# A change to a kernel

A Trainium2 kernel in Tile for eight cores. Each change is traced through the code before it is run; then its result is given, and at the end why.

## The inputs

From the reference program:

~~~python
kernel_name = 'mk_adj_resnorm_d1_adj_r2_d9d0b1'
_drawn_inputs = setup_float32
def setup_float32(seed: int=0):
    np.random.seed(seed)
    _w = jnp.asarray
    def _rec_inputs():
        import jax
        import jax.numpy as jnp
        _gk = jax.random.key(0)
        x = -0.0005207 + 1.001 * jax.random.normal(jax.random.fold_in(_gk, 1), (8192, 128), jnp.float32)
        _a = jax.random.bernoulli(jax.random.fold_in(_gk, 2), 0.000488281, (8192, 8192))
        _a = jnp.logical_or(_a, jnp.swapaxes(_a, -1, -2))
        _a = jnp.logical_or(_a, jnp.eye(8192, dtype=bool))
        _af = _a.astype(jnp.float32)
        adj = _af
        return (x, adj)
    x, adj = _rec_inputs()
    def _L0_gnn_setup():
        import jax, jax.numpy as jnp
        import numpy as np
        NEG_INF = -9000000000000000.0
        NEG_SLOPE = 0.2
        key = jax.random.key(0)
        k1, k2, k3, k4 = jax.random.split(key, 4)
        N, d_in, d_out = (4096, 128, 128)
        x = jax.random.normal(k1, (N, d_in), dtype=jnp.float32)
        adj = jax.random.randint(k2, (N, N), 0, 2).astype(jnp.float32)
        W = jax.random.normal(k3, (d_in, d_out), dtype=jnp.float32) * (1.0 / np.sqrt(d_in))
        a = jax.random.normal(k4, (2 * d_out,), dtype=jnp.float32) * (1.0 / np.sqrt(2 * d_out))
        return {'x': x, 'adj': adj, 'W': W, 'a': a}
    _L0_gnn_all = _L0_gnn_setup()
    _L0_gnn_in = {k: v for k, v in _L0_gnn_all.items() if k in ('W', 'a')}
    del _L0_gnn_all
    return {'x': x, 'adj': adj, 'L0_gnn_W': _L0_gnn_in['W'], 'L0_gnn_a': _L0_gnn_in['a']}
def setup_float32(seed=0):
    import zlib
    import numpy as np
    out = dict(_drawn_inputs(seed))
    spreads = {}
    factors = {}
    for name, (base, spread) in spreads.items():
        noise = np.random.default_rng([zlib.crc32(name.encode()), seed]).standard_normal(out[name].shape)
        drawn = base * np.exp(spread * noise) if base else spread * noise
        out[name] = jnp.asarray(drawn.astype(out[name].dtype))
    for name, factor in factors.items():
        out[name] = (out[name] * factor).astype(out[name].dtype)
    return out
def setup_inputs():
    return {k: jnp.asarray(v).astype(jnp.bfloat16) for k, v in setup_float32(0).items()}
~~~

## The kernel

This version passes the check below.

~~~python
from concourse import bass, mybir
from concourse.libnrt import PhysicalAddress, get_dma_mask_from_physical, logical_to_physical_core_id
BF = mybir.dt.bfloat16
F32 = mybir.dt.float32
Alu = mybir.AluOpType
Act = mybir.ActivationFunctionType
AX = mybir.AxisListType
ENG = mybir.EngineType
D = 128
R = 1024
RT = R // 128
U = 32
NP = 4
PC = 2
NO = RT // PC
LIM = 40.0
LOGK = -40.0
RCLAMP = 2.718281828 ** (0.8 * LIM + 0.5 + LOGK)
def input_shard_spec():
    return {"adj": (("core_a", "core_b", "hbm"), None), "x": (("core_a", "core_b", "hbm"), None)}
def kernel(tc, ins, outs):
    nc = tc.nc
    x, adj, W, a = ins["x"], ins["adj"], ins["L0_gnn_W"], ins["L0_gnn_a"]
    out = outs[0]
    SYNC = mybir.DependencyInfo(mybir.DependencyClass.Sync, mybir.DependencyReason.DATA)
    POOL_UNITS = {u for u in range(U - 4) if u % 10 in (1, 3, 5, 7)}
    NBUF = 20
    with (
        tc.sbuf_pool(name="const", bufs=1) as cp,
        tc.sbuf_pool(name="adjp", bufs=NBUF) as ap_,
        tc.sbuf_pool(name="work", bufs=3) as wp,
        tc.psum_pool(name="psum", bufs=1) as pp,
        tc.manual_schedule(),
    ):
        def const(name, shape, dtype=F32):
            return cp.tile(shape, dtype, name=name)
        x_own = const("x_own", [128, RT, D], BF)
        w_sb = const("w_sb", [128, D], BF)
        a_sb = const("a_sb", [128, 2, D], BF)
        ident = const("ident", [128, 128], BF)
        ident_f = const("ident_f", [128, 128])
        zero = const("zero", [128, 512], BF)
        mhalf = const("mhalf", [128, PC])
        logk = const("logk", [128, 1])
        prod = const("prod", [128, 2, D])
        wa = const("wa", [128, 2])
        wa4 = const("wa4", [128, 4], BF)
        wlo = const("wlo", [128, 2])
        wsb = const("wsb", [128, 2, 128], BF)
        wmean = const("wmean", [128, 1])
        wc = const("wc", [128, D], BF)
        xT = const("xT", [128, 2, 2, 64, 4], BF)
        xTn = xT[:].rearrange("d a h q t -> d (a h q t)").rearrange("d (n m) -> d n m", n=RT)
        xTo = xT[:].rearrange("d a h q t -> d a t (h q)")
        xw_own = const("xw_own", [128, RT, D], BF)
        xw = const("xw", [128, NP, 8, 2, D], BF)
        t_own = const("t_own", [128, RT])
        c_own = const("c_own", [128, RT])
        tcol = const("tcol", [128, 8, RT])
        s_own = const("s_own", [128, RT])
        ts0 = const("ts0", [128, RT, 4])
        rb = const("rb", [128, 2, 2, 256], BF)
        b_col = const("b_col", [128, 8, RT])
        adjd = const("adjd", [128, RT], BF)
        ro = const("ro", [128, RT])
        bo = const("bo", [128, RT])
        nod = const("nod", [128, RT])
        dfix = const("dfix", [128, RT])
        dg = const("dg", [128, RT, 128], BF)
        rec = const("rec", [128, D + 1])
        every = const("every", [128, 8, RT, D], BF)
        y_all = const("y_all", [128, RT, D], BF)
        xc = const("xc", [128, RT, D])
        xs = const("xs", [128, RT])
        xm = const("xm", [128, RT])
        zs = const("zs", [128, RT, 2, 64])
        v = const("v", [128, RT, D])
        vj = const("vj", [128, PC, D], BF)
        ss = const("ss", [128, RT])
        rstd = const("rstd", [128, RT])
        rs = const("rs", [128, RT])
        nc.sync.dma_start(out=x_own[:].rearrange("p (a t) d -> p a t d", a=2), in_=x[:, :].rearrange("(a p t) d -> p a t d", a=2, t=4))
        nc.scalar.dma_start(out=w_sb[:], in_=W[:, :])
        nc.sync.dma_start(out=a_sb[:], in_=a[:].rearrange("(o k d) -> o k d", o=1, k=2).to_broadcast([128, 2, D]))
        adj_v = adj[:, :].rearrange("(a p t) (r k j) -> p a t k r j", a=2, t=4, r=8, k=NP)
        adj_t = []
        def load_adj(after=None):
            u = len(adj_t)
            at = ap_.tile([128, 4, 2, 256], BF, name="at")
            k, r = u % 16 // 4, u % 4 * 2
            ld = nc.sync.dma_start(out=at[:], in_=adj_v[:, u // 16, :, k, r:r + 2, :])
            if after is not None:
                tc.add_manual_dep(ld.ins, after.ins.name, SYNC, reason="behind the exchange")
            adj_t.append(at)
        for _ in range(3):
            load_adj()
        pid = nc.sync.partition_id()
        nc.gpsimd.memset(ident[:], 1.0)
        nc.gpsimd.affine_select(out=ident[:], in_=ident[:], pattern=[[-1, 128]], compare_op=Alu.is_equal,
                                fill=0.0, base=0, channel_multiplier=1)
        nc.vector.memset(zero[:], 0.0)
        nc.vector.memset(logk[:], LOGK)
        nc.vector.memset(mhalf[:], -0.5)
        nc.vector.tensor_copy(ident_f[:], ident[:])
        zT = pp.tile([128, 2, 512], F32, name="zT")
        sc = zT[:, 0, 0:RT * 4].rearrange("p (n k) -> p n k", k=4)
        for _ in range(6):
            nc.tensor.matmul(zT[:, 1, :], zero[:, 0:128], zero[:], start=True, stop=True)
        nc.vector.tensor_tensor(prod[:], a_sb[:], w_sb[:].rearrange("p (o d) -> p o d", o=1).to_broadcast([128, 2, D]),
                                Alu.mult)
        nc.vector.tensor_reduce(out=wa[:], in_=prod[:], axis=AX.X, op=Alu.add)
        nc.vector.tensor_copy(wa4[:, 0:2], wa[:])
        nc.vector.tensor_tensor(wlo[:], wa[:], wa4[:, 0:2], Alu.subtract)
        nc.vector.tensor_copy(wa4[:, 2:4], wlo[:])
        pt = pp.tile([128, 2, 8, 128], BF, name="pta", bufs=3)
        for h in range(2):
            for k in range(4):
                nc.tensor.transpose(pt[:, h, k, :], x_own[:, h * 4 + k, :], ident[:])
        nc.vector.tensor_copy(xTo[:, 0], pt[:, 0, 0:4])
        nc.scalar.copy(xTo[:, 1], pt[:, 1, 0:4])
        for n in range(RT):
            nc.tensor.matmul(sc[:, n, :], xTn[:, n], wa4[:], start=True, stop=True)
        for k in range(2):
            nc.vector.tensor_scalar(wsb[:, k, :], zero[:, 0:128], wa4[:, 2 * k:2 * k + 1], None, Alu.add)
        nc.vector.tensor_reduce(out=wmean[:], in_=w_sb[:], axis=AX.X, op=Alu.add)
        nc.vector.tensor_copy(ts0[:], sc)
        t_inst = nc.vector.tensor_tensor(t_own[:], ts0[:, :, 1], ts0[:, :, 3], Alu.add)
        nc.vector.tensor_scalar(wmean[:], wmean[:], -1.0 / D, None, Alu.mult)
        nc.vector.tensor_scalar(wc[:], w_sb[:], wmean[:], None, Alu.add)
        nc.scalar.activation(c_own[:], t_own[:], Act.Exp, scale=0.2)
        sbc = pp.tile([128, 2, 512], F32, name="pta", bufs=3)
        for al in range(2):
            for h in range(2):
                for k in range(2):
                    nc.tensor.matmul(sbc[:, al, h * 256:(h + 1) * 256], wsb[:, k, :],
                                     xT[:, al, h].rearrange("d q t -> d t q"),
                                     start=k == 0, stop=k == 1)
        pw = pp.tile([128, 2, 4, D], F32, name="pta", bufs=3)
        for n in range(RT):
            nc.tensor.matmul(pw[:, n // 4, n % 4, :], xTn[:, n], wc[:], start=True, stop=True)
        nc.vector.tensor_copy(xw_own[:, :, D - 1], c_own[:])
        def evac_xw(n):
            src, dst, c = pw[:, n // 4, n % 4, 0:D - 1], xw_own[:, n, 0:D - 1], c_own[:, n:n + 1]
            if n % 2:
                return nc.vector.tensor_scalar(dst, src, c, None, Alu.mult)
            return nc.scalar.activation(dst, src, Act.Copy, scale=c)
        evac_xw(0)
        e_inst = evac_xw(1)
        ccm = tc.collective(replica_groups=[list(range(8))], shared_outs=[tcol[:], xw[:], every[:]], sems=1 + NP + NO)
        cc = ccm.__enter__()
        inc = cc.remote_dma_broadcast_einops(tcol[:], t_own[:], remote_sem=cc.sems[0], repeat="R p f -> S p R f")
        def send_xw(k):
            inc = cc.remote_dma_broadcast_einops(
                xw[:, k].rearrange("p r e d -> p r (e d)"), xw_own[:, 2 * k:2 * k + 2, :].rearrange("p n d -> p (n d)"),
                remote_sem=cc.sems[1 + k], repeat="R p f -> S p R f")
            cc.wait_inc(cc.sems[1 + k], inc, acquire=[xw[:, k]])
        send_xw(0)
        cc.wait_inc(cc.sems[0], inc, acquire=[tcol[:]])
        for al in range(2):
            rba = rb[:, al].rearrange("p h f -> p (h f)")
            nc.scalar.activation(rba, sbc[:, al, :], Act.Exp, bias=logk[:], scale=-0.8)
            nc.vector.tensor_scalar(rba, rba, RCLAMP, None, Alu.min)
            if al == 0:
                nc.scalar.activation(b_col[:], tcol[:], Act.Exp, bias=logk[:], scale=0.8)
        for n in range(2, RT):
            evac_xw(n)
        nc.gpsimd.tensor_copy(rec[:, 0:D - 1], ident_f[:, 0:D - 1])
        nc.gpsimd.tensor_scalar(rec[:, D - 1:D], ident_f[:, D - 1:D], 1.0, None, Alu.subtract)
        nc.gpsimd.tensor_copy(rec[:, D:D + 1], ident_f[:, D - 1:D])
        jobs = [
            lambda: nc.vector.tensor_tensor(s_own[:], ts0[:, :, 0], ts0[:, :, 2], Alu.add),
            lambda: nc.scalar.activation(ro[:], s_own[:], Act.Exp, bias=logk[:], scale=-0.8),
            lambda: nc.scalar.activation(bo[:], t_own[:], Act.Exp, bias=logk[:], scale=0.8),
            lambda: nc.vector.tensor_scalar(ro[:], ro[:], RCLAMP, None, Alu.min),
            lambda: nc.vector.tensor_scalar(nod[:], adjd[:], 0.0, None, Alu.is_le),
            lambda: nc.vector.tensor_tensor(bo[:], bo[:], ro[:], Alu.max),
            lambda: nc.vector.tensor_tensor(dfix[:], bo[:], nod[:], Alu.mult),
        ]
        for n in range(RT):
            jobs.append(lambda n=n: nc.scalar.activation(dg[:, n, :], ident[:], Act.Copy, scale=dfix[:, n:n + 1]))
        for t in range(RT):
            jobs.append(lambda t=t: nc.scalar.activation(xc[:, t, :], x_own[:, t, :], Act.Copy, accum_out=xs[:, t:t + 1]))
        jobs.append(lambda: nc.scalar.mul(xm[:], xs[:], -1.0 / D))
        for t in range(RT):
            jobs.append(lambda t=t: nc.scalar.activation(xc[:, t, :], x_own[:, t, :], Act.Identity, bias=xm[:, t:t + 1]))
        pts, pTs, gts = {}, {}, {}
        def tile_of(u, e):
            return u % 16 // 4, u % 4 * 2 + e // 2, e % 2
        def stage_tr(u):
            at = adj_t[u]
            pt = pp.tile([128, 2, 4, 4, 64], BF, name="pta", bufs=3)
            for e in range(4):
                for t in range(4):
                    for h in range(2):
                        q = slice(h * 64, (h + 1) * 64)
                        nc.tensor.transpose(pt[:, h, e, t, :], at[q, t, e // 2, e % 2 * 128:e % 2 * 128 + 128], ident[q, q])
            pts[u] = pt
        def stage_g(u):
            gt = wp.tile([128, 2, 4, 256], BF, name="gt", bufs=4)
            for e in range(4):
                k, r, e2 = tile_of(u, e)
                n = 2 * k + e2
                nc.vector.tensor_scalar(gt[:, :, e, :], rb[:, u // 16], b_col[:, r, n:n + 1], None, Alu.max)
            gts[u] = gt
        def stage_ew(u):
            pT = wp.tile([128, 2, 4, 256], BF, name="pT", bufs=8)
            f = lambda ap: ap.rearrange("p h e r -> p (h e r)")
            pin = pts[u][:].rearrange("p h e t q -> p (h e t q)")
            if u in POOL_UNITS:
                av = wp.tile([128, 2048], BF, name="av", bufs=2)
                nc.scalar.activation(av[:], pin, Act.Sign)
                last = nc.gpsimd.tensor_tensor(f(pT[:]), av[:], f(gts[u][:]), Alu.mult)
            else:
                last = nc.vector.tensor_tensor(f(pT[:]), pin, f(gts[u][:]), Alu.min)
            pTs[u] = pT
            return last
        done = [0, 0]
        def stage_mm(u):
            al = u // 16
            for e in range(4):
                k, r, e2 = tile_of(u, e)
                nc.tensor.matmul(zT[:, al, :], xw[:, k, r, e2, :], pTs[u][:, :, e, :],
                                 start=(not done[al] and e == 0), stop=(done[al] == 15 and e == 3))
            done[al] += 1
            if done[al] == (12 if al == 0 else 4):
                for n in range(4 * al, 4 * al + 4):
                    h, q0 = n % 4 // 2, n % 2 * 32
                    z = zT[:, al, h * 256:(h + 1) * 256].rearrange("d (t q) -> d t q", q=64)
                    nc.tensor.matmul(
                        z[:, :, q0:q0 + 32], xw_own[:, n, :], dg[:, n, :].rearrange("k (q t) -> k t q", t=4),
                        start=False, stop=False, skip_group_check=True)
        out_v = out[:, :].rearrange("(r a p t) d -> p a r t d", r=8, a=2, t=4)
        def evac_z(al):
            t4 = slice(al * 4, al * 4 + 4)
            zv = zT[:, al, :].rearrange("p (h t q) -> p h t q", h=2, q=64)
            nc.scalar.copy(zs[:, t4, 0, :], zv[:, 0])
            nc.vector.tensor_copy(zs[:, t4, 1, :], zv[:, 1])
        def residual(c):
            ph = pp.tile([128, PC, 512], F32, name="pta", bufs=3)
            for k in range(PC):
                t = c * PC + k
                nc.tensor.matmul(ph[:, k, 0:D + 1], zs[:, t, :, :].rearrange("p h q -> p (h q)"), rec[:], start=True, stop=True)
            nc.vector.reciprocal(rs[:, c * PC:(c + 1) * PC], ph[:, :, D])
            for k in range(PC):
                t = c * PC + k
                nc.vector.scalar_tensor_tensor(v[:, t, :], ph[:, k, 0:D], rs[:, t:t + 1], xc[:, t, :], Alu.mult, Alu.add)
                nc.scalar.activation(vj[:, k, :], v[:, t, :], Act.Square, accum_out=ss[:, t:t + 1])
        def finish(c):
            ts_ = slice(c * PC, (c + 1) * PC)
            nc.gpsimd.tensor_scalar(rstd[:, ts_], ss[:, ts_], 1.0 / D, 1e-5, Alu.mult, Alu.add)
            nc.gpsimd.tensor_tensor(rstd[:, ts_], rstd[:, ts_], mhalf[:], Alu.pow)
            for k in range(PC):
                t = c * PC + k
                nc.vector.tensor_scalar(y_all[:, t, :], v[:, t, :], rstd[:, t:t + 1], None, Alu.mult)
        def to_rank0(cs):
            for arm in tc.SwitchCoreId([ENG.Pool, ENG.SP]):
                rank = arm.logical % 8
                first = arm.logical - rank
                node = arm.node_id_4
                dst = logical_to_physical_core_id(first, node)
                for c in cs:
                    ts_ = slice(c * PC, (c + 1) * PC)
                    al, t0 = c * PC // 4, c * PC % 4
                    sem = cc.sems[1 + NP + c]
                    if rank:
                        pa = PhysicalAddress.from_phys(dst, node_id=node)
                        cc.remote_dma(every[:, rank, ts_, :], y_all[:, ts_, :], remote_sem=sem, pid=pa.pnc, routing_id=pa.rid,
                                      dma_engine_mask=get_dma_mask_from_physical(int(arm) % 128, dst))
                    else:
                        inc = sum(bin(get_dma_mask_from_physical(logical_to_physical_core_id(first + r, node), dst)).count("1")
                                  for r in range(1, 8))
                        cc.wait_inc(sem, inc, acquire=[every[:, 1:8, ts_, :]])
                        nc.sync.dma_start(out=out_v[:, al, 0, t0:t0 + PC, :], in_=y_all[:, ts_, :])
                        nc.sync.dma_start(out=out_v[:, al, 1:8, t0:t0 + PC, :], in_=every[:, 1:8, ts_, :])
        load_adj(after=e_inst)
        nc.sync.dma_start(
            out=adjd[:], in_=adj[:, :].flatten()[bass.ds(pid * R, R, 8 * R + 1)].rearrange("(n p) -> p n", n=RT))
        for _ in range(2):
            load_adj()
        pieces = {1: 1, 3: 2, 5: 3}
        half = [lambda: evac_z(0), lambda: residual(0), lambda: residual(1), lambda: finish(0), lambda: finish(1)]
        sched = {}
        for u in range(U):
            sched.setdefault(u // 2 + (3 if u in POOL_UNITS else 1), []).append(u)
        for b in range(U // 2 + 3):
            us = [u for u in (2 * b, 2 * b + 1) if u < U]
            for u in us:
                stage_tr(u)
            for u in sorted(us, key=lambda u: u not in POOL_UNITS):
                stage_g(u)
            for u in sorted(us, key=lambda u: u not in POOL_UNITS):
                last = stage_ew(u)
                if u in pieces:
                    send_xw(pieces[u])
                    if u != 1:
                        load_adj(after=last)
                elif u == 0:
                    load_adj(after=last)
            while len(adj_t) < min(U, [10, 14, U][min(b, 2)], 2 * b + 2 + NBUF):
                load_adj()
            if b >= 2:
                for _ in range(min(3, len(jobs))):
                    jobs.pop(0)()
            for u in sched.get(b, []):
                stage_mm(u)
            if done[0] == 16 and half:
                half.pop(0)()
                if not half:
                    to_rank0([0, 1])
        evac_z(1)
        residual(2)
        residual(3)
        finish(2)
        to_rank0([2])
        finish(3)
        to_rank0([3])
        ccm.__exit__(None, None, None)
~~~

## The check

Each version is built for the chip and then run in the instruction-level simulator with its race detector on. The run must end, and the outputs must be finite and agree with the reference within bounds. A version can fail by a data race, a semaphore race, a deadlock, NaN or inf, wrong values, a read of memory that it has not written, or a refusal by the build. The simulator fills memory that was never written with NaN and refuses most reads of bytes that still belong to an earlier tile. Tile gives a tile its slot at its first write; tiles of one tag take their slots in the order in which the code first writes them, while other ready work may be reordered; a deadlock over slots is found when the kernel is built.

## Change 1, to the kernel above

~~~diff
--- before.py
+++ after.py
@@ -23,8 +23,9 @@
     x, adj, W, a = ins["x"], ins["adj"], ins["L0_gnn_W"], ins["L0_gnn_a"]
     out = outs[0]
     SYNC = mybir.DependencyInfo(mybir.DependencyClass.Sync, mybir.DependencyReason.DATA)
-    POOL_UNITS = {u for u in range(U - 4) if u % 10 in (1, 3, 5, 7)}
-    NBUF = 20
+    POOL_UNITS = {0, 2, 5, 7, 9, 12, 16, 18, 20, 23, 25, 27}
+    ACT_G = {9, 12, 18, 20, 23, 25}
+    NBUF = 18
     with (
         tc.sbuf_pool(name="const", bufs=1) as cp,
         tc.sbuf_pool(name="adjp", bufs=NBUF) as ap_,
@@ -61,6 +62,7 @@
         ts0 = const("ts0", [128, RT, 4])
         rb = const("rb", [128, 2, 2, 256], BF)
         b_col = const("b_col", [128, 8, RT])
+        nb_col = const("nb_col", [128, 8, RT])
         adjd = const("adjd", [128, RT], BF)
         ro = const("ro", [128, RT])
         bo = const("bo", [128, RT])
@@ -168,6 +170,7 @@
         nc.gpsimd.tensor_scalar(rec[:, D - 1:D], ident_f[:, D - 1:D], 1.0, None, Alu.subtract)
         nc.gpsimd.tensor_copy(rec[:, D:D + 1], ident_f[:, D - 1:D])
         jobs = [
+            lambda: nc.scalar.mul(nb_col[:], b_col[:], -1.0),
             lambda: nc.vector.tensor_tensor(s_own[:], ts0[:, :, 0], ts0[:, :, 2], Alu.add),
             lambda: nc.scalar.activation(ro[:], s_own[:], Act.Exp, bias=logk[:], scale=-0.8),
             lambda: nc.scalar.activation(bo[:], t_own[:], Act.Exp, bias=logk[:], scale=0.8),
@@ -196,12 +199,24 @@
                         nc.tensor.transpose(pt[:, h, e, t, :], at[q, t, e // 2, e % 2 * 128:e % 2 * 128 + 128], ident[q, q])
             pts[u] = pt
         def stage_g(u):
+            if u in ACT_G:
+                return
             gt = wp.tile([128, 2, 4, 256], BF, name="gt", bufs=4)
             for e in range(4):
                 k, r, e2 = tile_of(u, e)
                 n = 2 * k + e2
                 nc.vector.tensor_scalar(gt[:, :, e, :], rb[:, u // 16], b_col[:, r, n:n + 1], None, Alu.max)
             gts[u] = gt
+        def act_g(u):
+            gt = gts[u] = wp.tile([128, 2, 4, 256], BF, name="gta", bufs=2)
+            for e in range(4):
+                k, r, e2 = tile_of(u, e)
+                n = 2 * k + e2
+                yield lambda e=e, r=r, n=n: dif.append(wp.tile([128, 2, 256], F32, name="dif", bufs=2)) or nc.scalar.activation(
+                    dif[-1][:], rb[:, u // 16], Act.Relu, bias=nb_col[:, r, n:n + 1])
+                yield lambda e=e, r=r, n=n: nc.scalar.activation(
+                    gt[:, :, e, :], dif[-1][:], Act.Identity, bias=b_col[:, r, n:n + 1])
+        dif = []
         def stage_ew(u):
             pT = wp.tile([128, 2, 4, 256], BF, name="pT", bufs=8)
             f = lambda ap: ap.rearrange("p h e r -> p (h e r)")
@@ -245,10 +260,11 @@
                 t = c * PC + k
                 nc.vector.scalar_tensor_tensor(v[:, t, :], ph[:, k, 0:D], rs[:, t:t + 1], xc[:, t, :], Alu.mult, Alu.add)
                 nc.scalar.activation(vj[:, k, :], v[:, t, :], Act.Square, accum_out=ss[:, t:t + 1])
-        def finish(c):
+        def scale(c):
             ts_ = slice(c * PC, (c + 1) * PC)
             nc.gpsimd.tensor_scalar(rstd[:, ts_], ss[:, ts_], 1.0 / D, 1e-5, Alu.mult, Alu.add)
             nc.gpsimd.tensor_tensor(rstd[:, ts_], rstd[:, ts_], mhalf[:], Alu.pow)
+        def finish(c):
             for k in range(PC):
                 t = c * PC + k
                 nc.vector.tensor_scalar(y_all[:, t, :], v[:, t, :], rstd[:, t:t + 1], None, Alu.mult)
@@ -277,39 +293,54 @@
             out=adjd[:], in_=adj[:, :].flatten()[bass.ds(pid * R, R, 8 * R + 1)].rearrange("(n p) -> p n", n=RT))
         for _ in range(2):
             load_adj()
-        pieces = {1: 1, 3: 2, 5: 3}
-        half = [lambda: evac_z(0), lambda: residual(0), lambda: residual(1), lambda: finish(0), lambda: finish(1)]
+        pieces = {0: 1, 2: 2, 5: 3}
+        half = [lambda: evac_z(0), lambda: residual(0), lambda: (residual(1), scale(0)), lambda: scale(1),
+                lambda: finish(0), lambda: (finish(1), to_rank0([0, 1]))]
         sched = {}
+        gjobs = []
         for u in range(U):
             sched.setdefault(u // 2 + (3 if u in POOL_UNITS else 1), []).append(u)
         for b in range(U // 2 + 3):
             us = [u for u in (2 * b, 2 * b + 1) if u < U]
             for u in us:
                 stage_tr(u)
+                while gjobs and gjobs[0][0] <= u:
+                    for job in gjobs.pop(0)[1]:
+                        job()
             for u in sorted(us, key=lambda u: u not in POOL_UNITS):
                 stage_g(u)
             for u in sorted(us, key=lambda u: u not in POOL_UNITS):
                 last = stage_ew(u)
                 if u in pieces:
                     send_xw(pieces[u])
-                    if u != 1:
+                    if u:
                         load_adj(after=last)
-                elif u == 0:
+                elif u == 1:
                     load_adj(after=last)
             while len(adj_t) < min(U, [10, 14, U][min(b, 2)], 2 * b + 2 + NBUF):
                 load_adj()
+            for u in (2 * b + 6, 2 * b + 7):
+                if u in ACT_G:
+                    gjobs.append((u, list(act_g(u))))
             if b >= 2:
-                for _ in range(min(3, len(jobs))):
+                for _ in range(3):
+                    if gjobs:
+                        gjobs[0][1].pop(0)()
+                        if not gjobs[0][1]:
+                            gjobs.pop(0)
+                    elif jobs:
+                        jobs.pop(0)()
+                if len(jobs) > 17 or (jobs and not gjobs):
                     jobs.pop(0)()
             for u in sched.get(b, []):
                 stage_mm(u)
             if done[0] == 16 and half:
                 half.pop(0)()
-                if not half:
-                    to_rank0([0, 1])
         evac_z(1)
         residual(2)
         residual(3)
+        scale(2)
+        scale(3)
         finish(2)
         to_rank0([2])
         finish(3)
~~~

### Trace

1. The diff, hunk by hunk.
 - `POOL_UNITS` becomes an explicit set, `ACT_G = {9, 12, 18, 20, 23, 25}` is new, and `NBUF` goes from 20 to 18 (tag `at`).
 - New const `nb_col` [128, 8, RT], F32.
 - `jobs` gains a first entry, `nc.scalar.mul(nb_col[:], b_col[:], -1.0)`.
 - `stage_g` returns early for `ACT_G`. The generator `act_g` yields eight ScalarE jobs per unit, using tags `gta` (2 slots) and `dif` (2 slots).
 - `finish` is split into `scale` (GpSimd) and `finish` (VectorE).
 - `pieces` moves to units 0, 2 and 5. `half` has six entries, with `to_rank0([0, 1])` inside the last.
 - The main loop flushes `gjobs` after `stage_tr`, appends units 2b+6 and 2b+7, and pops up to three `gjobs` before any `jobs`.
 - The tail calls `scale(2)` and `scale(3)` before `finish`.

2. Space, in bytes per partition.
 - Consts come to about 64,256 with small tiles padded to 32 and `nb_col` at 256.
 - `at`: 18 × 4096 = 73,728.
 - Work pool: `gt` 16,384, `pT` 32,768, `av` 8,192, `gta` 8,192, `dif` 2 × 2048 = 4,096; sum 69,632.
 - The total is about 207,616. The Trainium skill's SBUF page gives about 208 KiB usable, 212,992, so some 5,300 bytes remain. It fits.

3. Does the identity behind `act_g` hold? `Relu(rb - b)` into F32 `dif`, then `Identity` plus `b`, gives max(rb, b), with rounding near fp32 level before the bf16 store. The operands are SBUF tensors and [128, 1] biases on ScalarE, which are legal forms. The arithmetic closes, provided `nb_col` holds -b.

4. Who writes `nb_col`, and when? The only writer is the first entry of `jobs`. Nothing before the main loop touches it, and `jobs` is popped only under `if b >= 2`.
 - b = 0: units 6 and 7 are tested against `ACT_G`; neither is in it.
 - b = 1: units 8 and 9 are tested; 9 is in it, so `gjobs = [(9, [8 lambdas])]`. No job is popped at b = 1.
 - b = 2, after `stage_tr(4)`: `gjobs[0][0] <= u` is 9 <= 4, false; also false for u = 5. Units 10 and 11 append nothing.
 - b = 2, pops: all three trips find `if gjobs:` true and run `gjobs[0][1].pop(0)()`. The `elif jobs` arm is not reached.
 - Only afterwards does `if len(jobs) > 17 or (jobs and not gjobs)` run.

5. Length of `jobs`: 1 (`nb_col`) + 7 (`s_own` to `dfix`) + 8 (`dg`) + 8 (`xc` sums) + 1 (`xm`) + 8 (`xc` centred) = 33. Since 33 > 17, the first pop of `jobs` does happen at b = 2, but as the fourth job of that trip.

6. The first three jobs for unit 9, by hand. `tile_of(9, 0)` gives k = 2, r = 2, e2 = 0, so n = 4. The first lambda issues `nc.scalar.activation(dif[-1][:], rb[:, 0], Act.Relu, bias=nb_col[:, 2, 4:5])`. The second adds `b_col[:, 2, 4:5]`. The third is e = 1: r = 2, n = 5, reading `nb_col[:, 2, 5:6]`. The fourth job is `nc.scalar.mul(nb_col[:], ...)`.

 Thus two reads of `nb_col` precede its only write in the code. All four instructions are on ScalarE under `tc.manual_schedule()`. Dependency tracking by access history would make the later write wait on the earlier reads; it cannot supply a value to them. Could a reorder rescue it? The mul is traced as a write after the read, so it must stay behind. The tile also has no slot yet, since it takes one at its first write. This is a read of never-written memory on every schedule.

7. Does the slower draining of `jobs` also matter for `dg`? `stage_mm` reads `dg[:, 0..3, :]` when `done[0]` reaches 12.
 - Matmuls per b in the first half: b1 {1}, b2 {3}, b3 {0, 4}, b4 {2, 6}, b5 {5, 8}, b6 {7, 10, 11}, for 11. At b = 7 the list is [9, 13], so unit 9 is the twelfth.
 - `gjobs` over the trips: b2 8 to 5; b3 adds unit 12, then three pops leave 2 of unit 9 and 8 of unit 12; b4 flushes unit 9 at `stage_tr(9)`, unit 12 8 to 5; b5 5 to 2; b6 flushes unit 12, adds unit 18, 8 to 5; b7 adds unit 20, three pops. It is never empty at a pop.
 - So `jobs` loses exactly one entry per trip for b = 2 to 7: `nb_col`, `s_own`, `ro`, `bo`, the clamp of `ro`, `nod`. The `bo` maximum, `dfix` and all eight `dg` entries are still queued.
 
 The four diagonal matmuls at b = 7 therefore read `dg` before any write. This is a second read of the same kind, later in the program than step 6.

8. Do the slots close?
 - `at`: at b = 2 the load bound is 2·2 + 2 + 18 = 24, so loads 18 to 23 take the slots of units 0 to 5, whose transposes are already traced.
 - `gta`: unit 18 first writes at b = 6, after `stage_ew(9)` at b = 4. Unit 20 starts at b = 8, after `stage_ew(12)` at b = 6. Unit 23 starts at b = 10, after `stage_ew(18)` at b = 9. Unit 25 starts at b = 11, after `stage_ew(20)` at b = 10.
 - `dif`: each tile is written by one job and read by the next on the same engine, so two slots rotate.
 
 No slot cycle appears here.

9. Exchange pieces: `send_xw(1)` moves to u = 0, `send_xw(2)` to u = 2 and `send_xw(3)` stays at u = 5. Each still has its own semaphore `cc.sems[1 + k]` with one wait. Tile k = 1 is first used by units 4 to 7, whose matmuls begin at b = 3. No new semaphore sharing is seen.

10. Tail: `scale(c)` writes `rstd` before `finish(c)` reads it, both in `half` (scale 0 and 1, then finish 0 and 1) and after the loop. Does `half` empty? `done[0]` reaches 16 at b = 9 with unit 12, and trips b = 9 to 18 are ten for six entries. That closes.

11. Weighing. The earliest fault is the bias read of `nb_col[:, 2, 4:5]` at b = 2, ahead of its only write; it does not depend on schedule. The `dg` read at b = 7 is of the same class and later. If the read were let through, NaN would enter `dif`, so NaN is the nearest alternative label; but the fault itself is a read of unwritten bytes in a tile without a slot. The forecast is a failure by a read of memory never written.

Verdict before the run: it reads memory that it has not written, or goes out of bounds (chance of passing: 2 in 100).

### Result

The version read memory that it had not written, or went out of bounds.

~~~text
concourse.bass_interp.WorkerFailure: Worker process crashed during simulation: 4 (exit code 1), 6 (exit code 1), 7 (exit code 1)
Worker 4 raised RuntimeError: Attempt to read data for sbuf tensor nb_col_133 (id: 31) accessed memory that's uninitialized
(The other workers' errors are in this exception's `raised`, and on stderr.)
~~~

## Trying a fix

Step 6 holds: `nb_col_133` is `nb_col`, whose mul stands behind its Relu reads; it belongs after `b_col`. Step 7 holds for `dg`. Likewise, `residual(0)` at b = 10 needs 26 other jobs, yet nine trips pop nine. `jobs` needs its old three per trip.

~~~diff
--- before.py
+++ after.py
@@ -165,4 +165,5 @@
             if al == 0:
                 nc.scalar.activation(b_col[:], tcol[:], Act.Exp, bias=logk[:], scale=0.8)
+                nc.scalar.mul(nb_col[:], b_col[:], -1.0)
         for n in range(2, RT):
             evac_xw(n)
@@ -171,5 +172,4 @@
         nc.gpsimd.tensor_copy(rec[:, D:D + 1], ident_f[:, D - 1:D])
         jobs = [
-            lambda: nc.scalar.mul(nb_col[:], b_col[:], -1.0),
             lambda: nc.vector.tensor_tensor(s_own[:], ts0[:, :, 0], ts0[:, :, 2], Alu.add),
             lambda: nc.scalar.activation(ro[:], s_own[:], Act.Exp, bias=logk[:], scale=-0.8),
@@ -331,5 +331,5 @@
                     elif jobs:
                         jobs.pop(0)()
-                if len(jobs) > 17 or (jobs and not gjobs):
+                for _ in range(min(3, len(jobs))):
                     jobs.pop(0)()
             for u in sched.get(b, []):
~~~

`nb_col` is now written before the loop. Of 32 jobs, 18 are traced by b = 7, where `dg[:, 0..3]` needs 11; 27 by b = 10, where `residual(0)` needs 26; 30 by b = 11, where `residual(1)` needs 28 and the second diagonal group 15. The rest go at b = 12. No tile grows, and the `gta`, `dif` and `pT` slots turn as before. What remains is a fault hidden in the moved exchange pieces or the tail, which looks unlikely. Chance of passing: 88 in 100.

The patched version passed the check.

The pass confirms that no unwritten read is left in the simulator; the patched version was not run on a chip. The patch cures the fault: the writes now come first in the code. It keeps `ACT_G`, `scale` and the new sets, and gives up the slower draining of `jobs` while `gjobs` is filled. No run tested the move of the multiply or the pop count alone. The code shows no further place to mend.

## Why change 1 failed

The rule, from the check: bytes must be written before they are read, and a write traced after a read cannot supply it. Before the change the per-partition scalar of each maximum in the main loop came from `b_col`, written ahead of the loop, and three `jobs` a trip kept `dg` and `xc` ahead of their readers.

A chip would be harmed: by the ScalarE formula `func(scale * in + bias)`, whatever bytes lie there enter as the bias, so `gta` can hold wrong values (not run).

The trace in hindsight. The forecast was right. Steps 4 to 6 decided it, and the message confirms the buffer.

The message does not settle step 7's second fault, but the count holds. The trace stopped there and did not follow `xc` to `residual(0)`, a third late writer that the same pop rate causes. Step 6's "no slot yet" is an inference that the message does not address; it reports uninitialized data. The failing version reached the simulator, so its build found no deadlock over slots, as step 8 held. The pass of the patched version agrees with steps 9 and 10, whose lines it keeps.

To carry over. When a change puts a buffer's only write into a queue of deferred jobs and its reads into another queue that is popped first, pop both by hand up to the first read. Recount also when each of the older queue's other outputs falls due, up to the last reader.
